# A change to a kernel

A Trainium2 kernel in Tile for eight cores. Each change is traced through the code before it is run; then its result is given, and at the end why.

## The inputs

From the reference program:

~~~python
kernel_name = 'mk_xattn_ffn_d2_seqx_r4_5e1875'
~~~

The reference program's inputs, by name, type and shape, before any split over the cores:

~~~text
x: bfloat16 [4, 512, 256]
ctx_1024: bfloat16 [4, 512, 256]
L0_xattn_Wq: bfloat16 [256, 16]
L0_xattn_bq: bfloat16 [16]
L0_xattn_Wk: bfloat16 [256, 16]
L0_xattn_bk: bfloat16 [16]
L0_xattn_Wv: bfloat16 [256, 16]
L0_xattn_bv: bfloat16 [16]
L0_xattn_Wc: bfloat16 [256, 256]
L0_xattn_bc: bfloat16 [256]
L0_xattn_Wo: bfloat16 [256, 256]
L0_xattn_bo: bfloat16 [256]
L0_ffn_gate_w: bfloat16 [8, 256]
L0_ffn_w_up: bfloat16 [8, 512, 256]
L0_ffn_w_down: bfloat16 [8, 256, 512]
L0_ffn_expert_bias: bfloat16 [8]
L1_xattn_Wq: bfloat16 [256, 256]
L1_xattn_bq: bfloat16 [256]
L1_xattn_Wk: bfloat16 [256, 256]
L1_xattn_bk: bfloat16 [256]
L1_xattn_Wv: bfloat16 [256, 256]
L1_xattn_bv: bfloat16 [256]
L1_xattn_Wo: bfloat16 [256, 256]
L1_xattn_bo: bfloat16 [256]
L1_ffn_Wg: bfloat16 [256, 12]
L1_ffn_Wup: bfloat16 [12, 256, 1024]
L1_ffn_bup: bfloat16 [12, 1024]
L1_ffn_Wdown: bfloat16 [12, 1024, 256]
L1_ffn_bdown: bfloat16 [12, 256]
~~~

## The kernel

This version passes the check below.

~~~python
from contextlib import ExitStack
from concourse import bass, mybir
from concourse.masks import make_identity
from concourse.replica_groups import CoreAddress, get_dma_mask_from_physical, logical_to_physical_core_id
BF = mybir.dt.bfloat16
F16 = mybir.dt.float16
F32 = mybir.dt.float32
U32 = mybir.dt.uint32
I32 = mybir.dt.int32
ALU = mybir.AluOpType
ACT = mybir.ActivationFunctionType
AX = mybir.AxisListType
ET = mybir.EngineType
def input_shard_spec():
    b = ("core_a", "core_b")
    return {"x": (b, None, None), "ctx_1024": (b, None, None)}
def kernel(tc, ins, outs):
    nc = tc.nc
    ins = {k: v[tuple(slice(None) for _ in v.shape)] for k, v in ins.items()}
    out = outs[0][:, :, :]
    with ExitStack() as st:
        cp = st.enter_context(tc.sbuf_pool(name="const", bufs=1))
        wp = st.enter_context(tc.sbuf_pool(name="work", bufs=2))
        dp = st.enter_context(tc.tile_pool(name="scratch", bufs=1, space=bass.MemoryType.DRAM))
        psx = ExitStack()
        ps = psx.enter_context(tc.psum_pool(name="psA", bufs=2))
        turn = [0]
        def bank(tag, dt=F32):
            return ps.tile([128, 512 if dt == F32 else 1024], dt, tag=tag, name=tag, bufs=2)
        def sps(dt=F32):
            turn[0] += 1
            return bank("s" if turn[0] % 2 else "c", dt)
        def op(dt=F32):
            return bank("o", dt)
        def sm(dt=F32):
            return bank("m", dt)
        half = nc.sync.partition_id() % 2
        ctx = cp.tile([128, 4, 256], BF, name="ctx", tag="ctx")
        nc.scalar.dma_start(out=ctx[:], in_=ins["ctx_1024"][0].rearrange("(b p) d -> p b d", p=128))
        xb = cp.tile([128, 2, 256], BF, name="xb")
        xv = ins["x"][0].rearrange("(t i two) d -> two i t d", t=2, two=2)
        nc.sync.dma_start(out=xb[:], in_=xv[bass.ds(half, 1)].rearrange("o i t d -> (o i) t d"))
        w0 = cp.tile([128, 2, 48], BF, name="w0")
        for i, n in enumerate(("Wk", "Wq", "Wv")):
            (nc.scalar if i < 2 else nc.sync).dma_start(out=w0[:, :, 16 * i:16 * i + 16], in_=ins["L0_xattn_" + n].rearrange("(k p) n -> p k n", p=128))
        def mat(name, eng=nc.sync):
            t = cp.tile([128, 2, ins[name].shape[1]], BF, name="m_" + name, tag="m_" + name)
            eng.dma_start(out=t[:], in_=ins[name].rearrange("(k p) n -> p k n", p=128))
            return t
        Wc0 = mat("L0_xattn_Wc")
        Wo0 = mat("L0_xattn_Wo")
        ident = cp.tile([128, 128], BF, name="ident")
        make_identity(nc, ident[:])
        b0c = cp.tile([16, 3], BF, name="b0c")
        for i, n in enumerate(("bk", "bq", "bv")):
            nc.gpsimd.dma_start(out=b0c[:, i:i + 1], in_=ins["L0_xattn_" + n].unsqueeze(1))
        bcv = cp.tile([128, 4], BF, name="bcv")
        nc.gpsimd.dma_start(out=bcv[:, 0:2], in_=ins["L0_xattn_bc"].rearrange("(k p) -> p k", p=128), allow_slow_non_contiguous=True)
        wu0 = cp.tile([128, 2, 8, 512], BF, name="wu0", tag="wu0")
        wd0 = cp.tile([128, 4, 8, 256], BF, name="wd0", tag="wd0")
        for e in range(8):
            nc.sync.dma_start_transpose(out=wu0[:, :, e, :], in_=ins["L0_ffn_w_up"][e])
            nc.sync.dma_start_transpose(out=wd0[:, :, e, :], in_=ins["L0_ffn_w_down"][e])
            if e == 0:
                Wk1 = mat("L1_xattn_Wk")
            elif e == 1:
                Wv1 = mat("L1_xattn_Wv")
            elif e == 2:
                Wq1 = mat("L1_xattn_Wq")
            elif e == 3:
                Wo1 = mat("L1_xattn_Wo")
        Wg1 = mat("L1_ffn_Wg")
        zero = cp.tile([128, 512], BF, name="zero")
        nc.vector.memset(zero[:].bitcast(F32), 0.0)
        mhalf = cp.tile([128, 1], F32, name="mhalf")
        nc.vector.memset(mhalf[:], -0.5)
        ones = cp.tile([1, 1], BF, name="ones")
        nc.vector.memset(ones[:], 1.0)
        allone = cp.tile([128, 128], BF, name="allone")
        nc.vector.memset(allone[:], 1.0)
        bdp = cp.tile([128, 256], BF, name="bdp")
        nc.vector.memset(bdp[:], 0.0)
        bupp = cp.tile([128, 128], BF, name="bupp")
        nc.vector.memset(bupp[:], 0.0)
        nc.sync.dma_start(out=bdp[0:12, :], in_=ins["L1_ffn_bdown"][:, :])
        nc.sync.dma_start(out=bupp[0:96, :], in_=ins["L1_ffn_bup"].rearrange("e (m p) -> (e m) p", p=128))
        wu1, wd1 = [], []
        for e in range(12):
            t = cp.tile([128, 2, 1024], BF, name=f"wu1_{e}")
            nc.sync.dma_start(out=t[:], in_=ins["L1_ffn_Wup"][e].rearrange("(k p) n -> p k n", p=128))
            wu1.append(t)
            t = cp.tile([128, 8, 256], BF, name=f"wd1_{e}")
            nc.sync.dma_start(out=t[:], in_=ins["L1_ffn_Wdown"][e].rearrange("(k p) n -> p k n", p=128))
            wd1.append(t)
        wpad = []
        for nm_ in ("k", "q"):
            t = cp.tile([128, 2, 16, 32], BF, name="wpad_" + nm_, tag="wpad_" + nm_)
            bt = cp.tile([1, 16, 32], BF, name="bpad_" + nm_)
            nc.vector.memset(t[:].rearrange("p a b c -> p (a b c)").bitcast(F32), 0.0)
            nc.gpsimd.memset(bt[:].rearrange("p a b -> p (a b)").bitcast(F32), 0.0)
            if nm_ == "k":
                nc.gpsimd.memset(bt[:, :, 0:1], 1.0)
            wpad.append((t, bt))
        kbd = cp.tile([128, 16, 512], BF, name="kbd", tag="kbd")
        for g in range(2):
            nc.gpsimd.memset(kbd[:, 4 * g:4 * g + 4].rearrange("p a b -> p (a b)").bitcast(F32), 0.0)
        mv = cp.tile([128, 2, 2], F32, name="mv")
        ve = cp.tile([128, 2], F32, name="ve")
        rs = cp.tile([128, 2], F32, name="rs")
        stt = cp.tile([128, 2, 6], F32, name="stt")
        xn = cp.tile([128, 2, 256], BF, name="xn")
        xTs = [cp.tile([128, 2, 256], BF, name=f"xT{i}") for i in range(2)]
        def ln(x, t):
            nc.vector.bn_stats(stt[:, t, :], x[:, t, :])
            nc.vector.bn_aggr(mv[:, t, :], stt[:, t, :])
            last = nc.vector.tensor_scalar_add(ve[:, t:t + 1], mv[:, t, 1:2], 1e-5)
            nc.gpsimd.tensor_tensor(rs[:, t:t + 1], ve[:, t:t + 1], mhalf[:], op=ALU.pow)
            nc.vector.tensor_scalar(out=xn[:, t, :], in0=x[:, t, :], scalar1=mv[:, t, 0:1], scalar2=rs[:, t:t + 1], op0=ALU.subtract, op1=ALU.mult)
            return last
        def tr(a, dst, t):
            p = sm(BF)
            for k in range(2):
                nc.tensor.transpose(p[:, k * 128:k * 128 + 128], a[:, t, k * 128:(k + 1) * 128], ident[:])
            nc.vector.tensor_copy(dst[:, :, t * 128:(t + 1) * 128], p[:, 0:256].rearrange("p (k n) -> p k n", k=2))
        def keep(n, src):
            j = bank("s")
            for _ in range(n):
                nc.tensor.matmul(j[:, 0:src.shape[-1]], lhsT=zero[:, 0:128], rhs=src, start=True, stop=True)
        keep(6, zero[:])
        ctxT = cp.tile([128, 2, 512], BF, name="ctxT", tag="ctxT")
        for k in range(2):
            p = sm(BF)
            for b in range(4):
                nc.tensor.transpose(p[:, b * 128:(b + 1) * 128], ctx[:, b, k * 128:(k + 1) * 128], ident[:])
            nc.scalar.copy(ctxT[:, k, :], p[:, 0:512])
        for t in range(2):
            nc.vector.bn_stats(stt[:, t, :], xb[:, t, :])
            nc.vector.bn_aggr(mv[:, t, :], stt[:, t, :])
        nc.vector.tensor_scalar_add(ve[:], mv[:, :, 1], 1e-5)
        nc.gpsimd.tensor_tensor(rs[:], ve[:], mhalf[:].to_broadcast([128, 2]), op=ALU.pow)
        for t in range(2):
            nc.vector.tensor_scalar(out=xn[:, t, :], in0=xb[:, t, :], scalar1=mv[:, t, 0:1], scalar2=rs[:, t:t + 1], op0=ALU.subtract, op1=ALU.mult)
        b0f = cp.tile([16, 3], F32, name="b0f")
        nc.gpsimd.tensor_copy(b0f[:], b0c[:])
        p = sm()
        for k in range(2):
            nc.tensor.matmul(p[0:16, :], lhsT=w0[:, k, 0:16], rhs=ctxT[:, k, :], start=(k == 0), stop=(k == 1))
        k0T = cp.tile([16, 512], BF, name="k0T")
        nc.scalar.activation(out=k0T[:], in_=p[0:16, :], func=ACT.Identity, bias=b0f[:, 0:1])
        (wkp, bkp), (wqp, bqp) = wpad
        def pad(i, w_):
            t, bt = wpad[i]
            nc.gpsimd.tensor_copy(t[:, :, :, 1:17], w_[:].rearrange("p k (h i) -> p k h i", i=16))
            nc.gpsimd.tensor_copy(bt[:, :, 1:17], brow[:, i, :].rearrange("p (h i) -> p h i", i=16))
        brow = cp.tile([1, 2, 256], BF, name="brow")
        nc.gpsimd.dma_start(out=brow[:, 0, :], in_=ins["L1_xattn_bk"].unsqueeze(0))
        bob = cp.tile([128, 2, 256], BF, name="bob")
        nc.gpsimd.dma_start(out=bob[:, 0, :], in_=ins["L0_xattn_bo"].partition_broadcast(128))
        gw = cp.tile([8, 256], BF, name="gw")
        nc.gpsimd.dma_start(out=gw[:], in_=ins["L0_ffn_gate_w"][:, :])
        ssel = cp.tile([128, 16], F32, name="ssel")
        nc.vector.reduce_sum(ssel[:], ident[:].rearrange("p (h i) -> p i h", i=16), axis=AX.X)
        sselb = cp.tile([128, 16], BF, name="sselb")
        nc.vector.tensor_copy(sselb[:], ssel[:])
        q0T = cp.tile([16, 256], BF, name="q0T")
        nm = cp.tile([128, 2], F32, name="nm")
        sums = cp.tile([128, 2], F32, name="sums")
        P0 = cp.tile([128, 2, 512], BF, name="P0", tag="P0")
        xT = xTs[0]
        def attn0(t):
            tr(xn, xT, t)
            p = sm()
            for k in range(2):
                nc.tensor.matmul(p[0:16, 0:128], lhsT=w0[:, k, 16:32], rhs=xT[:, k, t * 128:(t + 1) * 128], start=(k == 0), stop=(k == 1))
            nc.vector.tensor_scalar(out=q0T[:, t * 128:(t + 1) * 128], in0=p[0:16, 0:128], scalar1=b0f[:, 1:2], scalar2=0.25, op0=ALU.add, op1=ALU.mult)
            S = sps()
            nc.tensor.matmul(S[:], lhsT=q0T[:, t * 128:(t + 1) * 128], rhs=k0T[:], start=True, stop=True)
            nc.vector.tensor_reduce(out=nm[:, t:t + 1], in_=S[:], axis=AX.X, op=ALU.max, negate=True)
            nc.scalar.activation(out=P0[:, t, :], in_=S[:], func=ACT.Exp, bias=nm[:, t:t + 1], accum_out=sums[:, t:t + 1])
        p = op()
        for m in range(2):
            for k in range(2):
                nc.tensor.matmul(p[:, 16 * m:16 * m + 16], lhsT=Wc0[:, k, m * 128:(m + 1) * 128], rhs=sselb[:], start=(k == 0), stop=(k == 1))
        wcs = cp.tile([128, 2, 16], BF, name="wcs")
        nc.vector.tensor_copy(wcs[:].rearrange("p a b -> p (a b)"), p[:, 0:32])
        p = op()
        for k in range(2):
            nc.tensor.matmul(p[0:16, 0:256], lhsT=wcs[:, k, :], rhs=Wo0[:, k, :], start=(k == 0), stop=(k == 1))
        weff = cp.tile([16, 256], BF, name="weff")
        nc.vector.tensor_copy(weff[:], p[0:16, 0:256])
        p = op()
        for k in range(2):
            nc.tensor.matmul(p[0:16, :], lhsT=w0[:, k, 32:48], rhs=ctxT[:, k, :], start=(k == 0), stop=(k == 1))
        v0T = cp.tile([16, 512], BF, name="v0T")
        nc.scalar.copy(v0T[:], p[0:16, :])
        p = op()
        for k in range(2):
            nc.tensor.matmul(p[:, 0:256], lhsT=bcv[:, k:k + 1].to_broadcast([128, 128]), rhs=Wo0[:, k, :], start=(k == 0), stop=False)
        nc.tensor.matmul(p[:, 0:256], lhsT=b0c[:, 2:3].to_broadcast([16, 128]), rhs=weff[:], start=False, stop=True)
        bsum = cp.tile([128, 256], F32, name="bsum")
        nc.vector.tensor_tensor(bsum[:], p[:, 0:256], bob[:, 0, :], op=ALU.add)
        xr = cp.tile([128, 2, 256], F32, name="xr", tag="xa")
        for t in range(2):
            nc.gpsimd.tensor_tensor(xr[:, t, :], xb[:, t, :], bsum[:], op=ALU.add)
        attn0(0)
        attn0(1)
        vw = cp.tile([128, 4, 256], BF, name="vw", tag="x2")
        for b2 in range(2):
            p = op()
            for bb in range(2):
                b = b2 * 2 + bb
                nc.tensor.matmul(p[:, bb * 256:bb * 256 + 256], lhsT=v0T[:, b * 128:(b + 1) * 128], rhs=weff[:], start=True, stop=True)
            nc.vector.tensor_copy(vw[:, b2 * 2:b2 * 2 + 2, :].rearrange("p a b -> p (a b)"), p[:])
        PT = cp.tile([128, 4, 256], BF, name="PT", tag="q1")
        rinv = cp.tile([128, 2], F32, name="rinv")
        def pt0(t):
            p = sm(BF)
            for b in range(4):
                nc.tensor.transpose(p[:, b * 128:b * 128 + 128], P0[:, t, b * 128:(b + 1) * 128], ident[:])
            nc.vector.tensor_copy(PT[:, :, t * 128:(t + 1) * 128], p[:, 0:512].rearrange("p (b n) -> p b n", b=4))
            nc.vector.reciprocal(rinv[:, t:t + 1], sums[:, t:t + 1])
        pt0(0)
        pt0(1)
        p = op(BF)
        for k in range(2):
            nc.tensor.transpose(p[:, k * 8:k * 8 + 8], gw[:, k * 128:(k + 1) * 128], ident[0:8, 0:8])
        gwT = cp.tile([128, 2, 8], BF, name="gwT")
        nc.vector.tensor_copy(gwT[:].rearrange("p a b -> p (a b)"), p[:, 0:16])
        iota8 = cp.tile([128, 12], F32, name="iota8")
        nc.gpsimd.iota(iota8[:], pattern=[[1, 12]], base=0, channel_multiplier=0, allow_small_or_imprecise_dtypes=True)
        bqk = cp.tile([128, 2, 4], F32, name="bqk")
        def pad_bias(i):
            pad(i, (Wk1, Wq1)[i])
            p = sm()
            for g in range(4):
                nc.tensor.matmul(p[:, g:g + 1], lhsT=wpad[i][1][:, 4 * g:4 * g + 4, :].rearrange("p a b -> p (a b)"), rhs=ones[:], start=True, stop=True)
            nc.vector.tensor_scalar_mul(bqk[:, i, :], p[:, 0:4], (1.0, 0.25)[i])
        k1T = cp.tile([128, 4, 512], BF, name="k1T", tag="k1T")
        v1 = cp.tile([128, 4, 16, 17], BF, name="v1")
        def keys(g):
            p = op()
            for k in range(2):
                nc.tensor.matmul(p[:], lhsT=wkp[:, k, 4 * g:4 * g + 4, :].rearrange("p a b -> p (a b)"), rhs=ctxT[:, k, :], start=(k == 0), stop=(k == 1))
            nc.scalar.activation(out=k1T[:, g, :], in_=p[:], func=ACT.Identity, bias=bqk[:, 0, g:g + 1])
        def kspread(g):
            for j in range(4):
                nc.gpsimd.tensor_copy(kbd[32 * j:32 * j + 32, 4 * g + j, :], k1T[32 * j:32 * j + 32, g, :])
        Gm = cp.tile([128, 4, 128], BF, name="Gm")
        jsel = cp.tile([128, 4], BF, name="jsel")
        fl1 = cp.tile([128, 1], BF, name="fl1")
        flag = cp.tile([1, 1], I32, name="flag")
        def bound_gram():
            p = sm()
            for g in range(4):
                for a in range(3):
                    w_ = (wqp[:, a] if a < 2 else bqp)[:, 4 * g:4 * g + 4, :].rearrange("p a b -> p (a b)")
                    nc.tensor.matmul(p[:, g * 128:(g + 1) * 128], lhsT=w_, rhs=w_, start=(a == 0), stop=(a == 2))
            for j in range(4):
                r_ = slice(32 * j, 32 * j + 32)
                nc.scalar.copy(Gm[r_, :, r_], p[r_, :].rearrange("p (g c) -> p g c", g=4)[:, :, r_])
        def bound_keys(g):
            p = op()
            nc.tensor.matmul(p[:], lhsT=Gm[:, g, :], rhs=k1T[:, g, :], start=True, stop=True)
            nc.scalar.copy(kg[g], p[:])
            nc.gpsimd.tensor_tensor(kg[g], kg[g], k1T[:, g, :], op=ALU.mult)
        SAFE = 1.0
        def bound_flag():
            p = sm()
            for b in range(4):
                for g in range(4):
                    nc.tensor.matmul(p[:, 16 * b + 4 * g:16 * b + 4 * g + 4], lhsT=kg[g][:, b * 128:(b + 1) * 128], rhs=jsel[:], start=True, stop=True)
            nc.vector.reduce_max(fl1[:], p[:, 0:64], axis=AX.X)
            p = sm(BF)
            nc.tensor.transpose(p[0:1, 0:128], fl1[:], ident[:])
            fm = cp.tile([1, 1], F32, name="fm")
            nc.vector.reduce_max(fm[:], p[0:1, 0:128], axis=AX.X)
            nc.vector.tensor_scalar(out=flag[:], in0=fm[:], scalar1=SAFE, scalar2=0.5, op0=ALU.is_le, op1=ALU.is_lt)
        fl = []
        def true_max(t):
            gp = nc.gpsimd
            if not fl:
                fl.append(nc.values_load_multi_w_load_instructions(flag[0:1, 0:1], engines=(ET.Pool,), min_val=0, max_val=1, skip_runtime_bounds_check_because="a comparison result")[1][0])
            nb = 2 * (t + 1)
            qc = slice(t * 128, (t + 1) * 128)
            with tc.If(fl[0]):
                rows = [cp.tile([128, 8, 128], BF, name=f"rows{t}{i}", tag=tag) for i, tag in enumerate(("ctx", "wpad_k"))]
                sa = cp.tile([128, 4, 128], F32, name=f"sa{t}", tag="ctxT")
                tm = cp.tile([128, 4, 128], F32, name=f"tm{t}", tag="xc")
                kk = cp.tile([128, 4, 16], BF, name=f"kk{t}", tag="kk")
                mb = cp.tile([1, 128], BF, name=f"mb{t}", tag="mb")
                kd = dp.tile([128, 4, 512], BF, name=f"kd{t}")
                qd = dp.tile([128, 4, 128], BF, name=f"qd{t}")
                md = dp.tile([4, 128], F32, name=f"md{t}")
                gp.dma_start(out=kd[:], in_=k1T[:])
                gp.dma_start(out=qd[:], in_=q1[:, :, qc])
                S, T = sa[:, 0:nb], tm[:, 0:nb]
                for h in range(16):
                    g, j = h // 4, h % 4
                    for b in range(nb):
                        gp.dma_start(out=kk[:, b, :], in_=kd[32 * j + 1:32 * j + 17, g, b * 128:(b + 1) * 128].rearrange("i k -> k i"), allow_slow_non_contiguous=True)
                    for i in range(16):
                        if i % 8 == 0:
                            gp.dma_start(out=rows[i // 8][:], in_=qd[32 * j + 1 + i:32 * j + 9 + i, g, :].partition_broadcast(128))
                        gp.tensor_tensor(T if i else S, kk[:, 0:nb, i:i + 1].to_broadcast([128, nb, 128]), rows[i // 8][:, i % 8:i % 8 + 1, :].to_broadcast([128, nb, 128]), op=ALU.mult)
                        if i:
                            gp.tensor_tensor(S, S, T, op=ALU.add)
                    gp.tensor_tensor(S[:, 2 * t, 0:64], S[:, 2 * t, 0:64], mask[:, 0:64], op=ALU.add)
                    gp.tensor_tensor(S[:, 2 * t + 1, 64:128], S[:, 2 * t + 1, 64:128], mask[:, 64:128], op=ALU.add)
                    gp.tensor_scalar_add(S[:, 2 * t + 1, 0:64], S[:, 2 * t + 1, 0:64], -1e30)
                    gp.tensor_reduce(out=T[0:1], in_=S, axis=AX.C, op=ALU.max)
                    for b in range(nb):
                        gp.dma_start(out=md[b:b + 1, :], in_=T[0:1, b, :])
                    gp.dma_start(out=S[0:nb, 0, :], in_=md[0:nb, :])
                    gp.tensor_reduce(out=T[0:1, 0, :], in_=S[0:nb, 0, :], axis=AX.C, op=ALU.max)
                    gp.tensor_scalar_mul(mb[:], T[0:1, 0, :], -1.0)
                    gp.dma_start(out=q1[32 * j:32 * j + 1, g, qc], in_=mb[:])
        def values(b):
            p = op()
            for k in range(2):
                nc.tensor.matmul(p[:, 0:256], lhsT=ctxT[:, k, b * 128:(b + 1) * 128], rhs=Wv1[:, k, :], start=(k == 0), stop=(k == 1))
            nc.scalar.copy(v1[:, b, :, 0:16], p[:, 0:256].rearrange("p (h i) -> p h i", i=16))
        pad_bias(0)
        eb = cp.tile([128, 8], BF, name="eb")
        nc.gpsimd.dma_start(out=eb[:], in_=ins["L0_ffn_expert_bias"].partition_broadcast(128))
        nc.gpsimd.dma_start(out=brow[:, 1, :], in_=ins["L1_xattn_bq"].unsqueeze(0))
        pidt = cp.tile([128, 1], U32, name="pidt")
        nc.gpsimd.dma_start(out=bcv[:, 2:4], in_=ins["L1_xattn_bv"].rearrange("(k p) -> p k", p=128), allow_slow_non_contiguous=True)
        nc.gpsimd.dma_start(out=bob[:, 1, :], in_=ins["L1_xattn_bo"].partition_broadcast(128))
        nc.gpsimd.dma_start(out=pidt[:], in_=nc.partition_id_tensor.ap().flatten()[0:1].partition_broadcast(128))
        nc.gpsimd.memset(Gm[:].rearrange("p a b -> p (a b)").bitcast(F32), 0.0)
        nc.gpsimd.memset(jsel[:], 0.0)
        for j in range(4):
            nc.gpsimd.memset(jsel[32 * j:32 * j + 32, j:j + 1], 1.0)
        for g in range(2, 4):
            nc.gpsimd.memset(kbd[:, 4 * g:4 * g + 4].rearrange("p a b -> p (a b)").bitcast(F32), 0.0)
        x1 = cp.tile([128, 2, 256], F32, name="x1", tag="xc")
        xTf = xTs[1]
        sc = cp.tile([128, 2, 8], F32, name="sc")
        bi = cp.tile([128, 2, 8], F32, name="bi")
        w2 = cp.tile([128, 2, 8], F32, name="w2")
        t8 = cp.tile([128, 2, 8], F32, name="t8")
        i8 = cp.tile([128, 2, 8], U32, name="i8")
        ws = cp.tile([128, 2, 2, 8], F32, name="ws")
        def av0(t):
            p = sm()
            for b in range(4):
                mm = nc.tensor.matmul(p[:, 0:256], lhsT=PT[:, b, t * 128:(t + 1) * 128], rhs=vw[:, b, :], start=(b == 0), stop=(b == 3))
            nc.vector.scalar_tensor_tensor(out=x1[:, t, :], in0=p[:, 0:256], scalar=rinv[:, t:t + 1], in1=xr[:, t, :], op0=ALU.mult, op1=ALU.add)
            return ln(x1, t), mm
        def gate0_mm(t):
            tr(xn, xTf, t)
            p = sm()
            for k in range(2):
                nc.tensor.matmul(p[:, 0:8], lhsT=xTf[:, k, t * 128:(t + 1) * 128], rhs=gwT[:, k, :], start=(k == 0), stop=(k == 1))
            nc.scalar.activation(out=sc[:, t, :], in_=p[:, 0:8], func=ACT.Exp, scale=-1.0)
        def gate0_sel(t):
            nc.vector.tensor_scalar_add(sc[:, t, :], sc[:, t, :], 1.0)
            nc.vector.reciprocal(sc[:, t, :], sc[:, t, :])
            nc.vector.tensor_tensor(bi[:, t, :], sc[:, t, :], eb[:], op=ALU.add)
            nc.vector.max(out=t8[:, t, :], in_=bi[:, t, :])
            nc.vector.max_index(out=i8[:, t, :], in_max=t8[:, t, :], in_values=bi[:, t, :])
            nc.vector.tensor_tensor(ws[:, t], iota8[:, 0:8].unsqueeze(1).to_broadcast([128, 2, 8]), i8[:, t, 0:2].unsqueeze(2).to_broadcast([128, 2, 8]), op=ALU.is_equal)
            nc.vector.tensor_tensor(bi[:, t, :], ws[:, t, 0, :], ws[:, t, 1, :], op=ALU.add)
            nc.vector.tensor_tensor(w2[:, t, :], bi[:, t, :], sc[:, t, :], op=ALU.mult)
            nc.vector.tensor_tensor(w2[:, t, :], w2[:, t, :], sc[:, t, :], op=ALU.mult)
        last, _ = av0(0)
        with tc.issue_after(last.ins):
            _, mm = av0(1)
        gate0_mm(0)
        x2 = cp.tile([128, 2, 256], F32, name="x2", tag="x2")
        hs = {}
        def up0(t, e):
            u = sps()
            for m in range(4):
                for k in range(2):
                    nc.tensor.matmul(u[:, m * 128:m * 128 + 128], lhsT=wu0[:, k, e, m * 128:(m + 1) * 128], rhs=xTf[:, k, t * 128:(t + 1) * 128], start=(k == 0), stop=(k == 1))
            h = wp.tile([128, 512], BF, name="h0")
            r = wp.tile([128, 512], BF, name="r0")
            if t and e in (3, 5, 7):
                nc.vector.tensor_scalar_max(r[:], u[:], 0.0)
            else:
                nc.scalar.activation(out=r[:], in_=u[:], func=ACT.Relu)
            nc.vector.tensor_tensor(h[:], r[:], r[:], op=ALU.mult)
            hs[t, e] = h
        def down0(t, e):
            h = hs.pop((t, e))
            p = sm()
            for m in range(4):
                nc.tensor.matmul(p[:, 0:256], lhsT=h[:, m * 128:m * 128 + 128], rhs=wd0[:, m, e, :], start=(m == 0), stop=(m == 3))
            nc.vector.scalar_tensor_tensor(out=x2[:, t, :], in0=p[:, 0:256], scalar=w2[:, t, e:e + 1], in1=(x1 if e == 0 else x2)[:, t, :], op0=ALU.mult, op1=ALU.add)
        hpar = cp.tile([128, 1], U32, name="hpar")
        hf = cp.tile([128, 1], F32, name="hf")
        mi = cp.tile([128, 2, 64], F32, name="mi")
        with tc.issue_after(mm.ins):
            for g in range(4):
                keys(g)
        pad_bias(1)
        bound_gram()
        kgs = [cp.tile([128, 2, 512], BF, name=f"kg{i}", tag=tag) for i, tag in enumerate(("ctx", "wpad_k"))]
        kg = [kgs[g // 2][:, g % 2, :] for g in range(4)]
        up0(0, 0)
        gate0_sel(0)
        gate0_mm(1)
        up0(0, 1)
        down0(0, 0)
        gate0_sel(1)
        for g in range(4):
            kspread(g)
        for e in range(2, 8):
            up0(0, e)
            down0(0, e - 1)
            if e < 6:
                bound_keys(e - 2)
        up0(1, 0)
        down0(0, 7)
        bound_flag()
        up0(1, 1)
        down0(1, 0)
        nc.gpsimd.memset(v1[:], 1.0)
        for b in range(4):
            values(b)
        nc.gpsimd.iota(mi[:], pattern=[[0, 2], [2, 64]], base=0, channel_multiplier=-1, allow_small_or_imprecise_dtypes=True)
        with tc.issue_after(last.ins):
            nc.vector.tensor_single_scalar(hpar[:], pidt[:], 1, op=ALU.bitwise_and)
            nc.vector.tensor_copy(hf[:], hpar[:])
            mask = cp.tile([128, 128], BF, name="mask")
            nc.vector.tensor_scalar(out=mask[:], in0=mi[:].rearrange("p a b -> p (a b)"), scalar1=hf[:, 0:1], scalar2=0.0, op0=ALU.add, op1=ALU.is_lt)
            nc.vector.tensor_scalar_mul(mask[:], mask[:], -1e30)
        bres = cp.tile([128, 256], F32, name="bres", tag="P0")
        p = sm()
        for k in range(2):
            nc.tensor.matmul(p[:, 0:256], lhsT=bcv[:, 2 + k:3 + k].to_broadcast([128, 128]), rhs=Wo1[:, k, :], start=(k == 0), stop=(k == 1))
        nc.vector.tensor_tensor(bres[:], p[:, 0:256], bob[:, 1, :], op=ALU.add)
        q1 = cp.tile([128, 4, 256], BF, name="q1", tag="q1")
        os_ = [op(), op()]
        x3 = cp.tile([128, 2, 256], F32, name="x3", tag="xa")
        on = cp.tile([128, 2, 256], BF, name="on")
        oT = xTs[0]
        PA = [cp.tile([128, 2, 256], BF, name=f"PA{i}") for i in range(3)]
        PB = [cp.tile([128, 512], BF, name=f"PB{i}", tag="m_" + n) for i, n in enumerate(("L0_xattn_Wc", "L0_xattn_Wo", "L1_xattn_Wk"))]
        for t in PA:
            nc.gpsimd.memset(t[:, :, 0:64], 0.0)
        for t in PB:
            nc.gpsimd.memset(t[:, 0:64], 0.0)
        def qproj(t):
            tr(xn, xTs[0], t)
            p = sm()
            for g in range(4):
                for k in range(2):
                    nc.tensor.matmul(p[:, g * 128:(g + 1) * 128], lhsT=wqp[:, k, 4 * g:4 * g + 4, :].rearrange("p a b -> p (a b)"), rhs=xTs[0][:, k, t * 128:(t + 1) * 128], start=(k == 0), stop=(k == 1))
            for g in range(4):
                if g % 2:
                    nc.vector.tensor_scalar(out=q1[:, g, t * 128:(t + 1) * 128], in0=p[:, g * 128:(g + 1) * 128], scalar1=0.25, scalar2=bqk[:, 1, g:g + 1], op0=ALU.mult, op1=ALU.add)
                else:
                    nc.scalar.activation(out=q1[:, g, t * 128:(t + 1) * 128], in_=p[:, g * 128:(g + 1) * 128], func=ACT.Identity, bias=bqk[:, 1, g:g + 1], scale=0.25)
        BLK = (((1, 64, 128), (0, 0, 128)), ((3, 192, 256), (2, 128, 256), (0, 128, 256), (1, 128, 256)))
        def smm(s, t, h, c):
            for n, (b, lo, hi) in enumerate(BLK[t]):
                nc.tensor.matmul(s[:, c:c + hi - lo], lhsT=kbd[:, h, b * 128:(b + 1) * 128], rhs=q1[:, h // 4, lo:hi], start=True, stop=(n > 1))
                if n < 2:
                    nc.tensor.matmul(s[:, c:c + 64], lhsT=ident[:], rhs=mask[:, 64 * n:64 * n + 64], start=False, stop=True)
                c += hi - lo
        def scores_a(h):
            s = bank("c")
            for i in range(2):
                smm(s, 0, h + i, 192 * i)
            nc.scalar.activation(out=PA[h // 2 % 3][:, :, 64:256], in_=s[:, 0:384].rearrange("p (a c) -> p a c", a=2), func=ACT.Exp)
        def scores_b(h):
            s = sps()
            smm(s, 1, h, 0)
            return nc.scalar.activation(out=PB[h % 3][:, 64:512], in_=s[:, 0:448], func=ACT.Exp)
        def attnv(t, h):
            P = PB[h % 3] if t else PA[h // 2 % 3][:, h % 2]
            blocks = (3, 2, 0, 1) if t else (1, 0)
            for n, b in enumerate(blocks):
                i = nc.tensor.matmul(os_[t][:, h * 17:h * 17 + 17], lhsT=P[:, n * 128:(n + 1) * 128], rhs=v1[:, b, h, :], start=(n == 0), stop=(n == len(blocks) - 1))
            return i
        def post_norm(t):
            ov = os_[t][:, 0:272].rearrange("p (h i) -> p h i", i=17)
            ri = wp.tile([128, 16, 1], F32, name="ri")
            nc.vector.reciprocal(ri[:], ov[:, :, 16:17])
            return nc.vector.tensor_tensor(on[:, t, :].rearrange("p (h i) -> p h i", i=16), ov[:, :, 0:16], ri[:].to_broadcast([128, 16, 16]), op=ALU.mult)
        def post_wo(t):
            tr(on, oT, t)
            p = sm()
            for k in range(2):
                nc.tensor.matmul(p[:, 0:256], lhsT=oT[:, k, t * 128:(t + 1) * 128], rhs=Wo1[:, k, :], start=(k == 0), stop=(k == 1))
            nc.vector.tensor_tensor(x3[:, t, :], p[:, 0:256], x2[:, t, :], op=ALU.add)
            ln(x3, t)
        OH = cp.tile([128, 2, 3, 12], F32, name="OH")
        GT = cp.tile([128, 2, 3, 12], F32, name="GT")
        O = cp.tile([128, 2, 12], BF, name="O")
        G = cp.tile([128, 2, 12], BF, name="G")
        pm = cp.tile([128, 2, 12], F32, name="pm")
        Rf = cp.tile([128, 2, 24], F32, name="Rf")
        cnt = [cp.tile([1, 24], I32, name=f"cnt{t}") for t in range(2)]
        e3 = cp.tile([128, 2, 3], F32, name="e3")
        s3 = cp.tile([128, 2], F32, name="s3")
        slot = cp.tile([128, 2, 3], F32, name="slot")
        cwb = cp.tile([128, 2, 12], BF, name="cwb")
        sw = cp.tile([128, 2, 6], F32, name="sw")
        iob = iota8[:].unsqueeze(1).to_broadcast([128, 3, 12])
        mw = cp.tile([128, 8192], BF, name="mw", tag="wd0")
        ms = mw[:, 0:3072].rearrange("p (t e n) -> p t e n", t=2, e=12)
        sc3 = mw[:, 3072:5376].rearrange("p (t j n) -> p t j n", t=2, j=3)
        swT = mw[:, 5376:6144].rearrange("p (t b n) -> p t b n", t=2, b=3)
        hx = cp.tile([128, 8192], BF, name="hx", tag="wu0")
        hh = hx[:, 0:3072].rearrange("p (b m n) -> p b m n", b=3, m=8)
        xe = hx[:, 3072:4096].rearrange("p (b k n) -> p b k n", b=4, k=2)
        yT = [cp.tile([128, 2, 512], BF, name=f"yT{t}", tag=tag) for t, tag in enumerate(("ctx", "P0"))]
        y = hx[:, 6144:7680].rearrange("p (t b n) -> p t b n", t=2, b=3)
        cwT = cp.tile([128, 256], BF, name="cwT")
        tri = cp.tile([128, 128], BF, name="tri")
        iota0 = cp.tile([128, 128], BF, name="iota0")
        iota1 = cp.tile([128, 128], BF, name="iota1")
        iota384 = cp.tile([128, 384], F16, name="iota384")
        tokw = cp.tile([128, 2, 3, 2], BF, name="tokw")
        ebase = cp.tile([128, 3], F32, name="ebase")
        nc.gpsimd.memset(cwT[:], 0.0)
        nc.gpsimd.memset(tri[:], 1.0)
        nc.gpsimd.affine_select(out=tri[:], in_=tri[:], pattern=[[1, 128]], base=0, channel_multiplier=-1, compare_op=ALU.is_gt, fill=0.0)
        nc.gpsimd.iota(iota0[:], pattern=[[1, 128]], base=0, channel_multiplier=0, allow_small_or_imprecise_dtypes=True)
        nc.gpsimd.iota(iota1[:], pattern=[[1, 128]], base=1, channel_multiplier=0, allow_small_or_imprecise_dtypes=True)
        nc.gpsimd.iota(iota384[:], pattern=[[1, 384]], base=0, channel_multiplier=0, allow_small_or_imprecise_dtypes=True)
        nc.gpsimd.iota(tokw[:, :, :, 0], pattern=[[0, 2], [0, 3]], base=0, channel_multiplier=1, allow_small_or_imprecise_dtypes=True)
        nc.gpsimd.memset(ebase[:], 2.718281828459045)
        rt = [None, None]
        def route_logits(t):
            tr(xn, xTs[1], t)
            p = sm()
            for k in range(2):
                nc.tensor.matmul(p[:, 0:12], lhsT=xTs[1][:, k, t * 128:(t + 1) * 128], rhs=Wg1[:, k, :], start=(k == 0), stop=(k == 1))
            nc.vector.max(out=t8[:, t, :], in_=p[:, 0:12])
            nc.vector.max_index(out=i8[:, t, :], in_max=t8[:, t, :], in_values=p[:, 0:12])
        def route_choice(t):
            i8b = i8[:, t, 0:3].unsqueeze(2).to_broadcast([128, 3, 12])
            with nc.allow_low_precision("counts up to 3 are exact"):
                nc.vector.tensor_tensor(OH[:, t], iob, i8b, op=ALU.is_equal)
                nc.vector.tensor_reduce(out=O[:, t, :], in_=OH[:, t].rearrange("p j e -> p e j"), axis=AX.X, op=ALU.add)
                nc.vector.tensor_tensor(GT[:, t], iob, i8b, op=ALU.is_gt)
                nc.vector.tensor_reduce(out=G[:, t, :], in_=GT[:, t].rearrange("p j e -> p e j"), axis=AX.X, op=ALU.add)
        def route_count(t):
            p = sm()
            nc.tensor.matmul(p[:, 12:24], lhsT=allone[:], rhs=O[:, t, :], start=True, stop=True)
            nc.tensor.matmul(p[:, 0:12], lhsT=tri[:], rhs=O[:, t, :], start=True, stop=True)
            nc.tensor.matmul(p[:, 24:36], lhsT=allone[:], rhs=G[:, t, :], start=True, stop=True)
            nc.vector.tensor_scalar(out=cnt[t][0:1, 0:12], in0=p[0:1, 12:24], scalar1=1.0, scalar2=128.0, op0=ALU.max, op1=ALU.min)
            nc.vector.scalar_tensor_tensor(out=pm[:, t, :], in0=p[:, 0:12], scalar=1.0, in1=O[:, t, :], op0=ALU.add, op1=ALU.mult)
            nc.vector.tensor_copy(cnt[t][0:1, 12:24], p[0:1, 24:36])
            nc.vector.tensor_copy(Rf[:, t, 0:12], p[:, 0:12])
            nc.vector.tensor_tensor(Rf[:, t, 0:12], Rf[:, t, 0:12], p[:, 24:36], op=ALU.add)
        def weights_a(t):
            nc.vector.tensor_scalar(out=e3[:, t, :], in0=t8[:, t, 0:3], scalar1=t8[:, t, 0:1], scalar2=None, op0=ALU.subtract)
            nc.gpsimd.tensor_tensor(e3[:, t, :], ebase[:], e3[:, t, :], op=ALU.pow)
        def weights_b(t):
            nc.vector.reduce_sum(s3[:, t:t + 1], e3[:, t, :], axis=AX.X)
            nc.vector.reciprocal(s3[:, t:t + 1], s3[:, t:t + 1])
            nc.vector.tensor_scalar_mul(e3[:, t, :], e3[:, t, :], s3[:, t:t + 1])
            nc.vector.tensor_copy(tokw[:, t, :, 1], e3[:, t, :])
            nc.vector.tensor_tensor(GT[:, t], OH[:, t], e3[:, t].unsqueeze(2).to_broadcast([128, 3, 12]), op=ALU.mult)
            with nc.allow_low_precision("one nonzero term per sum"):
                nc.vector.tensor_reduce(out=cwb[:, t], in_=GT[:, t].rearrange("p j e -> p e j"), axis=AX.X, op=ALU.add)
            nc.vector.tensor_tensor(OH[:, t], OH[:, t], Rf[:, t, 0:12].unsqueeze(1).to_broadcast([128, 3, 12]), op=ALU.mult)
            nc.vector.tensor_reduce(out=slot[:, t, :], in_=OH[:, t], axis=AX.X, op=ALU.add)
            for j in range(3):
                nc.vector.tensor_scalar(out=sc3[:, t, j, :], in0=iota384[:], scalar1=slot[:, t, j:j + 1], scalar2=None, op0=ALU.is_equal)
        def slots(t):
            p = sm(BF)
            nc.tensor.transpose(p[0:12, 0:128], cwb[:, t, :], ident[:])
            nc.vector.tensor_copy(cwT[0:12, t * 128:(t + 1) * 128], p[0:12, 0:128])
            p = sm()
            for b in range(3):
                for j in range(3):
                    nc.tensor.matmul(p[:, 2 * b:2 * b + 2], lhsT=sc3[:, t, j, b * 128:(b + 1) * 128], rhs=tokw[:, t, j, :], start=(j == 0), stop=(j == 2))
            nc.vector.tensor_copy(sw[:, t, :], p[:, 0:6])
            for b in range(3):
                nc.vector.tensor_scalar(out=swT[:, t, b, :], in0=iota0[:], scalar1=sw[:, t, 2 * b:2 * b + 1], scalar2=sw[:, t, 2 * b + 1:2 * b + 2], op0=ALU.is_equal, op1=ALU.mult)
        why = "counts of 128 tokens clamped to 1..128; offsets sum 3 choices of 128 tokens"
        def load(eng, t, lo, lo_v, hi_v):
            return nc.values_load_multi_w_load_instructions(cnt[t][0:1, lo:lo + 12], engines=(eng,), min_val=lo_v, max_val=hi_v, skip_runtime_bounds_check_because=why)[1]
        rP = [nc.tensor.shape_register(g % 8) for g in range(24)]
        bP = [nc.tensor.shape_register(8 + g % 8) for g in range(24)]
        oP = [nc.tensor.shape_register(16 + g % 8) for g in range(24)]
        rA = [nc.scalar.shape_register(g) for g in range(24)]
        rD = [nc.vector.shape_register(g) for g in range(24)]
        nP = [None, None]
        def shapes_pe(k):
            i = 4 * k
            n = nP[k // 3][i % 12:i % 12 + 4]
            nc.tensor.move_shape(rP[i:i + 4], [[(1, c)] for c in n])
            nc.tensor.move_shape(bP[i:i + 4], [[(0, c), (1, 4)] for c in n])
            nc.tensor.move_shape(oP[i:i + 4], [[(1, c), (128, 4)] for c in n])
        def shapes_act(t):
            n = load(ET.Activation, t, 0, 1, 128)
            for i in range(0, 12, 4):
                nc.scalar.move_shape(rA[12 * t + i:12 * t + i + 4], [[(1, c), (128, 4)] for c in n[i:i + 4]])
        def shapes_dve(t):
            n = load(ET.DVE, t, 0, 1, 128)
            for i in range(0, 12, 4):
                nc.vector.move_shape(rD[12 * t + i:12 * t + i + 4], [[(1, c), (128, 2)] for c in n[i:i + 4]])
        def offsets(t):
            offs[t] = load(ET.DVE, t, 12, 0, 384)
        def onehot(t, e):
            nc.vector.tensor_scalar(out=ms[:, t, e, :], in0=iota1[:], scalar1=pm[:, t, e:e + 1], scalar2=None, op0=ALU.is_equal)
        offs = [None, None]
        def gather(t, e):
            p = sm()
            for k in range(2):
                nc.tensor.matmul(p[:, k * 128:k * 128 + 128].shape_from_register(rP[12 * t + e]), lhsT=xn[:, t, k * 128:(k + 1) * 128], rhs=ms[:, t, e, :].shape_from_register(rP[12 * t + e]), start=True, stop=True)
            nc.vector.tensor_copy(xe[:, e % 4].shape_from_register(rD[12 * t + e]), p[:, 0:256].rearrange("p (k n) -> p k n", k=2).shape_from_register(rD[12 * t + e]))
        def up(t, e):
            for m2 in range(2):
                u = bank("c" if m2 else "s")
                u4 = u[:].rearrange("p (m n) -> p m n", m=4)
                c = e * 8 + m2 * 4
                nc.tensor.matmul(u4.shape_from_register(oP[12 * t + e]), lhsT=bupp[:], rhs=ident[:, c:c + 4].unsqueeze(2).to_broadcast([128, 4, 128]).shape_from_register(bP[12 * t + e]), start=True, stop=False)
                for mm in range(4):
                    m = m2 * 4 + mm
                    for k in range(2):
                        last = nc.tensor.matmul(u[:, mm * 128:mm * 128 + 128].shape_from_register(rP[12 * t + e]), lhsT=wu1[e][:, k, m * 128:(m + 1) * 128], rhs=xe[:, e % 4, k, :].shape_from_register(rP[12 * t + e]), start=False, stop=(mm == 3 and k == 1))
                nc.scalar.activation(out=hh[:, e % 3, m2 * 4:m2 * 4 + 4, :].shape_from_register(rA[12 * t + e]), in_=u4.shape_from_register(rA[12 * t + e]), func=ACT.Gelu, bias=zb[:])
            return last
        def down(t, e):
            p = yp[e % 2]
            for d in range(2):
                for m in range(8):
                    nc.tensor.matmul(p[:, d * 128:d * 128 + 128].shape_from_register(rP[12 * t + e]), lhsT=wd1[e][:, m, d * 128:(d + 1) * 128], rhs=hh[:, e % 3, m, :].shape_from_register(rP[12 * t + e]), start=(m == 0), stop=(m == 7))
            return nc.vector.tensor_copy(yT[t][:, :, bass.ds(offs[t][e], 128)], p[:, 0:256].rearrange("p (d n) -> p d n", d=2))
        xo = cp.tile([128, 2, 256], BF, name="xo")
        def combine(t):
            p = sm(BF)
            for b in range(3):
                for d in range(2):
                    c = b * 256 + d * 128
                    nc.tensor.transpose(p[:, c:c + 128], yT[t][:, d, b * 128:b * 128 + 128], ident[:])
            nc.vector.tensor_copy(y[:, t, 0:2].rearrange("p a b -> p (a b)"), p[:, 0:512])
            nc.scalar.copy(y[:, t, 2], p[:, 512:768])
            q = sm()
            nc.tensor.matmul(q[:, 0:256], lhsT=cwT[:, t * 128:(t + 1) * 128], rhs=bdp[:], start=True, stop=False)
            for b in range(3):
                nc.tensor.matmul(q[:, 0:256], lhsT=swT[:, t, b, :], rhs=y[:, t, b], start=False, stop=(b == 2))
            nc.vector.tensor_tensor(xo[:, t, :], q[:, 0:256], x3[:, t, :], op=ALU.add)
        ln(x2, 0)
        nc.gpsimd.tensor_tensor(x2[:, 0, :], x2[:, 0, :], bres[:], op=ALU.add)
        qproj(0)
        true_max(0)
        for e in range(2, 8):
            up0(1, e)
            down0(1, e - 1)
        down0(1, 7)
        ln(x2, 1)
        nc.gpsimd.tensor_tensor(x2[:, 1, :], x2[:, 1, :], bres[:], op=ALU.add)
        qproj(1)
        true_max(1)
        for h in range(0, 16, 2):
            scores_a(h)
            if h >= 2:
                attnv(0, h - 2)
                attnv(0, h - 1)
        attnv(0, 14)
        attnv(0, 15)
        post_norm(0)
        post_wo(0)
        route_logits(0)
        route_choice(0)
        route_count(0)
        weights_a(0)
        for h in range(16):
            last_exp = scores_b(h)
            if h >= 2:
                attnv(1, h - 2)
        attnv(1, 14)
        last_pv = attnv(1, 15)
        zb = cp.tile([128, 1], F32, name="zb")
        nc.vector.tensor_single_scalar(zb[:], PB[0][:, 64:65], -1.0, op=ALU.is_equal)
        warm = cp.tile([128, 1], F32, name="warm")
        nc.scalar.activation(out=warm[:], in_=zb[:], func=ACT.Gelu)
        for e in range(2):
            onehot(0, e)
        shapes_dve(0)
        for e in range(2, 4):
            onehot(0, e)
        last_on = post_norm(1)
        with tc.issue_after(last_exp.ins):
            shapes_act(0)
        with tc.issue_after(last_pv.ins):
            nP[0] = load(ET.PE, 0, 0, 1, 128)
            shapes_pe(0)
        gather(0, 0)
        gather(0, 1)
        yp = [op(), op()]
        for p in yp:
            nc.tensor.matmul(p[:, 0:256], lhsT=ident[:], rhs=PB[0][:, 0:1].to_broadcast([128, 256]), start=True, stop=True)
        last_up = up(0, 0)
        with tc.issue_after(last_up.ins):
            post_wo(1)
        offsets(0)
        for e in range(4, 6):
            onehot(0, e)
        for g in range(24):
            t, e = g // 12, g % 12
            if g + 2 < 24:
                gather((g + 2) // 12, (g + 2) % 12)
            if g == 0:
                shapes_pe(1)
            else:
                last_up = up(t, e)
                copied = down((g - 1) // 12, (g - 1) % 12)
                with tc.issue_after(copied.ins):
                    if g < 4:
                        onehot(0, 2 * g + 4)
                        onehot(0, 2 * g + 5)
                    elif 5 <= g < 11:
                        onehot(1, 2 * (g - 5))
                        onehot(1, 2 * (g - 5) + 1)
                    if g == 5:
                        shapes_dve(1)
                        offsets(1)
                    if g == 7:
                        weights_b(0)
                    if g == 8:
                        weights_a(1)
                    if g == 12:
                        weights_b(1)
                if g == 2:
                    with tc.issue_after(last_up.ins):
                        route_logits(1)
                    with tc.issue_after(copied.ins):
                        route_choice(1)
                if g == 3:
                    with tc.issue_after(last_up.ins):
                        route_count(1)
            if g == 5:
                shapes_act(1)
            if g == 9:
                slots(0)
                nP[1] = load(ET.PE, 1, 0, 1, 128)
            if g % 4 == 1 and 2 <= g // 4 + 1 <= 5:
                shapes_pe(g // 4 + 1)
            if g == 15:
                combine(0)
            if g == 17:
                slots(1)
        down(1, 11)
        combine(1)
        every = cp.tile([128, 2, 8, 256], BF, name="every", tag="kbd")
        ov = out.rearrange("b (t i two) d -> b i t two d", t=2, two=2)
        with tc.collective(replica_groups=[list(range(8))], shared_outs=[every[:]], sems=4) as cc:
            for arm in tc.SwitchCoreId([ET.Pool, ET.SP, ET.Activation], n=128):
                base, r = arm.logical - arm.logical % 8, arm.logical % 8
                phys = [logical_to_physical_core_id(base + i) for i in range(8)]
                root = CoreAddress.from_physical(phys[0])
                masks = [get_dma_mask_from_physical(p_, phys[0]) for p_ in phys]
                for t in range(2):
                    cc.remote_dma(every[:, t, r, :], xo[:, t, :], remote_sem=cc.sems[r // 2], dma_engine_mask=masks[r], pid=root.pnc, routing_id=root.rid)
                if r == 0:
                    for b, eng in ((0, nc.sync), (1, nc.scalar), (2, nc.sync), (3, nc.scalar)):
                        cc.wait_inc(cc.sems[b], sum(2 * bin(m_).count("1") for m_ in masks[2 * b:2 * b + 2]), acquire=[every[:, :, 2 * b:2 * b + 2]])
                        for t in range(2):
                            eng.dma_start(out=ov[b][:, t], in_=every[:, t, 2 * b:2 * b + 2, :])
        psx.close()
~~~

## The check

Each version is built for the chip and then run in the instruction-level simulator with its race detector on. The run must end, and the outputs must be finite and agree with the reference within bounds. A version can fail by a data race, a semaphore race, a deadlock, NaN or inf, wrong values, a read of memory that it has not written, or a refusal by the build. The simulator fills memory that was never written with NaN and refuses most reads of bytes that still belong to an earlier tile. Tile gives a tile its slot at its first write; tiles of one tag take their slots in the order in which the code first writes them, while other ready work may be reordered; a deadlock over slots is found when the kernel is built.

## Change 1, to the kernel above

~~~diff
--- before.py
+++ after.py
@@ -460,15 +460,17 @@
                 if n < 2:
                     nc.tensor.matmul(s[:, c:c + 64], lhsT=ident[:], rhs=mask[:, 64 * n:64 * n + 64], start=False, stop=True)
                 c += hi - lo
+        ebb = cp.tile([128, 1], F32, name="ebb")
+        nc.vector.memset(ebb[:], 85.0)
         def scores_a(h):
             s = bank("c")
             for i in range(2):
                 smm(s, 0, h + i, 192 * i)
-            nc.scalar.activation(out=PA[h // 2 % 3][:, :, 64:256], in_=s[:, 0:384].rearrange("p (a c) -> p a c", a=2), func=ACT.Exp)
+            nc.scalar.activation(out=PA[h // 2 % 3][:, :, 64:256], in_=s[:, 0:384].rearrange("p (a c) -> p a c", a=2), func=ACT.Exp, bias=ebb[:])
         def scores_b(h):
             s = sps()
             smm(s, 1, h, 0)
-            return nc.scalar.activation(out=PB[h % 3][:, 64:512], in_=s[:, 0:448], func=ACT.Exp)
+            return nc.scalar.activation(out=PB[h % 3][:, 64:512], in_=s[:, 0:448], func=ACT.Exp, bias=ebb[:])
         def attnv(t, h):
             P = PB[h % 3] if t else PA[h // 2 % 3][:, h % 2]
             blocks = (3, 2, 0, 1) if t else (1, 0)
~~~

### Trace

1. Hunks in order.
 - A new tile `ebb`, [128, 1] F32, own tag in the bufs=1 pool `cp`. It is filled by `nc.vector.memset(ebb[:], 85.0)`.
 - `scores_a` gains `bias=ebb[:]`; it touches PSUM tag "c" and `PA[0..2]`.
 - `scores_b` gains the same operand; it touches tags "s"/"c" and `PB[0..2]`.
 - No bank, semaphore, index or shape of an existing tile changes.

2. Operand and ordering. Is `ebb` legal and written before it is read? It is fp32 in SBUF, one value per partition on 128 partitions, beside an output on 128 partitions. The Trainium skill's ScalarE page gives ACTIVATE a `[128,1]` per-partition pointer bias. The only writer is the Vector memset, which is traced before any call of `scores_a` or `scores_b`, and all 128 partitions are filled. Tile sees the write and the reads under one name and orders Activation behind Vector. Neighbours: the memset stands between the definitions of `smm` and `scores_a` and shares no bytes with them. The tag is new, so it displaces no older tile, and the growth is 4 bytes per partition before padding. This closes at `nc.vector.memset(ebb[:], 85.0)`.

3. What does the exponent receive? Each score is kbd^T q1. The k side has a constant 1 in row 0 of each head, from `nc.gpsimd.memset(bt[:, :, 0:1], 1.0)`. The q side has 0 in that row unless `true_max` puts -max there. `flag` is `(fm <= 1.0) < 0.5`, so `true_max` works only when the bound exceeds SAFE = 1.0. With the bound at most 1, |Wq k| is at most 1; a normalised row has length about 16 and the scale is 0.25, so |s| is at most about 4. Scores then lie around zero and no maximum is subtracted.

4. Does the Exp output itself overflow? ln of the fp32 maximum 3.4e38 is about 88.7. exp(85) is about 8.2e36, finite in bf16, which has the fp32 exponent range. A score near 1 gives about 2.2e37. Only a score above 3.7 would overflow alone, which is at the edge of the bound. Masked entries are -1e30 + 85 and give 0. So the P tiles are probably finite.

5. Does the sum overflow? `attnv` uses `rhs=v1[:, b, h, :]`, 17 columns, and column 16 stays 1 from `nc.gpsimd.memset(v1[:], 1.0)`, since `values(b)` writes only 0:16. Column 16 of `os_[t]` is therefore the plain sum of P over the keys, in fp32 PSUM. 3.4e38 / 8.2e36 is about 41.
 - First query rows: one or two visible keys, sum about 1e37, finite.
 - t=0, last row: blocks (1, 0), about 256 keys, sum about 256 x 8.2e36 = 2.1e39, above the maximum.
 - t=1, last row: blocks (3, 2, 0, 1), about 512 keys, about 4.2e39.

 With scores near zero every row seeing more than about 41 keys gets inf. Even scores of -1 only move the threshold to about 112 keys, and t=1 rows see at least 257.

6. Could the common factor cancel before that? The quotient is formed only in `post_norm`: `nc.vector.reciprocal(ri[:], ov[:, :, 16:17])`, then a multiply. The sum is already inf in PSUM. The reciprocal gives 0; a finite numerator then gives 0, and a numerator that has overflowed gives inf x 0 = NaN, which would pass through `tr(on, oT, t)` into `x3`. No line rescales between the Exp and the accumulation.

7. The other branch: if `flag` is 1, each row's maximum is 0 and the sum is exp(85) times the softmax denominator. It still overflows once that denominator exceeds about 41, which a spread-out row of up to 512 keys can reach. The input scale is not printed, so this branch is less certain; the fast path overflows plainly.

8. Other readers of P. `zb` compares `PB[0][:, 64:65]` with -1.0; P is non-negative, so the result is 0. `yp` multiplies by `PB[0][:, 0:1]`, in columns 0:64, which the Exp never writes and the Pool memset zeroed. Both remain sound.

9. Weighing. The build, ordering and memory checks close. The shift is algebraically neutral, but 85 leaves only 3.7 of exponent headroom, room for about 41 keys, while rows sum up to 512. The denominators overflow to inf in `attnv(0, ...)`, before any output comparison. Wrong finite values (zeroed attention) would be the second possibility if no inf were noticed. The forecast is inf on the way.

Verdict before the run: it produces NaN or inf (chance of passing: 6 in 100).

### Result

The version produced NaN or inf.

~~~text
concourse.bass_interp.WorkerFailure: Worker process crashed during simulation: 1 (exit code 1), 2 (exit code 1), 3 (exit code 1), 4 (exit code 1), 5 (exit code 1), 6 (exit code 1), 7 (exit code 1), 8 (exit code 1)
Worker 1 raised bass_rust.NonfiniteError: unnamed has 1 nonfinite elements, 0.04595588235294117%
(The other workers' errors are in this exception's `raised`, and on stderr.)
~~~

## Trying a fix

Step 5 found it. Worker 1's 1 element at 0.04595588235294117% is one of 2176 = 128 x 17, the shape of one `attnv` product, whose column 16 is the sum of P. The `memset` to 85.0 must leave room for 512 keys; the bias itself may stay.

~~~diff
--- before.py
+++ after.py
@@ -462,5 +462,5 @@
                 c += hi - lo
         ebb = cp.tile([128, 1], F32, name="ebb")
-        nc.vector.memset(ebb[:], 85.0)
+        nc.vector.memset(ebb[:], 64.0)
         def scores_a(h):
             s = bank("c")
~~~

At 64 a row of 512 keys with scores up to about 4 sums to at most about e^74.3, against an fp32 limit of e^88.7, so values have room too and the reciprocal stays normal. Where `true_max` works, the sum is smaller still. The factor cancels in `post_norm`, and masked entries stay 0. The remaining risk is rounding of the shifted exponent, a few parts in a million, far below bf16. Counts and space are unchanged. Chance of passing: 94 in 100.

The patched version passed the check.

The run confirms that a factor of exp(64) leaves the sums finite and the outputs within bounds; the patched version was not run on a chip. The patch cures the fault and keeps the bias in both `scores_a` and `scores_b`. It gives up only the size of the shift. The margin of about e^14 is computed for the worst case the bound allows; the run did not probe it.

## Why change 1 failed

The rule comes from arithmetic on the code: fp32 ends near 3.4e38, and the Trainium skill's PSUM page gives matmul accumulation as fp32. A factor that cancels on division must still fit in the sum that is divided by. The original kernel used no bias, so its sums had ample headroom.

On a chip the overflow would do harm too (not run): an inf denominator has reciprocal 0, so that head's row of attention becomes 0 or NaN.

The trace in hindsight. The forecast was right, and step 5 decided it: column 16 sums P in fp32 PSUM, with room for about 41 unit terms.

Two estimates rested on unprinted inputs. Step 5's case "With scores near zero every row seeing more than about 41 keys gets inf" would give about 43 overflowing rows in the first matmul on block 1, while the reported matmul had one element. Step 7's "the fast path overflows plainly" is therefore unproved: the result does not show whether `true_max` ran, nor whether the matmul was one of `attnv(0, ...)`, as step 9 has it, or of `attnv(1, ...)`. Nor does it show whether the one element lay in column 16 or in one of the 16 value columns, whose sums carry the same factor of exp(85). The pass of the patched version, which changes only the constant, confirms that its size was the fault but does not settle these points either.

To carry over. When a constant is added to the exponent of a softmax, check the sum over all visible keys, and the same sum weighted by the values, against the fp32 maximum, not just one exponential; a factor that cancels after division can overflow the accumulator first.
